# A change to a kernel

A Trainium2 kernel in Tile for eight cores. Each change is traced through the code before it is run; then its result is given, and at the end why.

## The inputs

From the reference program:

~~~python
kernel_name = 'mk_xattn_seq_d2_seqx_r4_8c29da'
~~~

The reference program's inputs, by name, type and shape, before any split over the cores:

~~~text
x: bfloat16 [2, 512, 320]
ctx_768: bfloat16 [2, 1024, 192]
L0_xattn_w_q: bfloat16 [320, 320]
L0_xattn_w_k: bfloat16 [192, 320]
L0_xattn_w_v: bfloat16 [192, 320]
L0_xattn_w_k_dis: bfloat16 [192, 320]
L0_xattn_w_v_dis: bfloat16 [192, 320]
L0_xattn_w_out: bfloat16 [320, 320]
L0_xattn_b_out: bfloat16 [320]
L1_xattn_Wq: bfloat16 [320, 320]
L1_xattn_Wk: bfloat16 [192, 320]
L1_xattn_Wv: bfloat16 [192, 320]
L1_xattn_Wo: bfloat16 [320, 320]
L1_xattn_bo: bfloat16 [320]
~~~

## The kernel

This version passes the check below.

~~~python
import contextlib
import concourse.bass as bass
from concourse import mybir
from concourse.kernels.custom_comms.operand import get_peer_info
from concourse.libnrt import PhysicalAddress, logical_to_physical_core_id
BF = mybir.dt.bfloat16
F32 = mybir.dt.float32
ALU = mybir.AluOpType
ACT = mybir.ActivationFunctionType
ET = mybir.EngineType
PS = bass.MemoryType.PSUM
EC = [(0, 112), (112, 112), (224, 96)]
SHIFT = 48.0
LOW, HIGH = 1e-33, 1e29
def input_shard_spec():
    return {
        "x": ("core_a", ("core_b", "hbm"), None),
        "ctx_768": ("core_a", None, None),
    }
def kernel(tc, ins, outs):
    nc = tc.nc
    out = outs[0]
    x, ctx = ins["x"], ins["ctx_768"]
    ctx0 = ctx[0, :, :]
    with (
        tc.tile_pool(name="const", bufs=1) as cp,
        tc.tile_pool(name="work", bufs=1) as wp,
        tc.tile_pool(name="pt", bufs=14) as ptp,
        tc.manual_schedule(),
        contextlib.ExitStack() as stack,
        contextlib.ExitStack() as kv_done,
    ):
        x_sb = cp.tile([128, 320], BF, name="x_sb")
        tok = cp.tile([128, 192], BF, name="tok")
        wq0 = cp.tile([112, 3, 320], BF, name="wq0")
        wkd = cp.tile([96, 2, 320], BF, name="wkd")
        wk0 = cp.tile([96, 2, 320], BF, name="wk0")
        wvd = cp.tile([96, 2, 320], BF, name="wvd")
        wv0 = cp.tile([96, 2, 320], BF, name="wv0")
        wout = cp.tile([80, 4, 320], BF, name="wout")
        ctx_sb = cp.tile([128, 2, 192], BF, name="ctx_sb")
        wk1 = cp.tile([96, 2, 384], BF, name="wk1")
        wq1 = cp.tile([112, 3, 384], BF, name="wq1")
        wv1 = cp.tile([96, 2, 320], BF, name="wv1")
        wo = cp.tile([128, 3, 320], BF, name="wo")
        b0 = cp.tile([128, 320], BF, name="b0")
        sel0 = cp.tile([128, 128], BF, name="sel0")
        k_sl = [cp.tile([128, 3, 256], BF, name=f"k{d}") for d in range(4)]
        v_sl = [cp.tile([128, 2, 20, 17], BF, name=f"v{d}") for d in range(4)]
        every = cp.tile([128, 8, 320], BF, name="every")
        kbd = cp.tile([80, 4, 2, 48], BF, name="kbd")
        vbd = cp.tile([80, 4, 2, 48], BF, name="vbd")
        def rows(eng, t, w):
            eng.dma_start(out=t[:, 0:2, 0:320], in_=w[0:224, :].rearrange("(c p) e -> p c e", p=112))
            eng.dma_start(out=t[0:96, 2, 0:320], in_=w[224:320, :])
        def dcs(eng, t, w):
            eng.dma_start(out=t[:, :, 0:320], in_=w[:, :].rearrange("(c p) e -> p c e", p=96))
        zero = cp.tile([128, 512], BF, name="zero")
        ones = cp.tile([128, 512], BF, name="ones")
        ot = cp.tile([128, 3, 128], BF, name="ot")
        eps = cp.tile([128, 512], BF, name="eps")
        tot = cp.tile([128, 2], BF, name="tot")
        ident = cp.tile([128, 128], BF, name="ident")
        nc.vector.memset(zero[:], 0.0)
        nc.vector.memset(tok[64:128, :], 0.0)
        nc.vector.memset(tok[32:64, :], 0.0)
        nc.vector.memset(b0[:], 0.0)
        nc.scalar.preload_act_table_set("natural_log_exp_and_others")
        quarter = nc.scalar.partition_id() % 4
        nc.scalar.dma_start(out=ctx_sb[:], in_=ctx0[bass.ds(quarter * 256, 256), :].rearrange("(p b) c -> p b c", b=2))
        nc.sync.dma_start(out=x_sb[:], in_=x[0, :, :])
        nc.gpsimd.dma_start(out=tok[0:32, :], in_=ctx0[0:32, :])
        nc.gpsimd.dma_start(out=tok[32:48, :], in_=ctx0[1008:1024, :])
        nc.gpsimd.memset(ident[:], 1.0)
        nc.gpsimd.affine_select(out=ident[:], in_=ident[:], compare_op=ALU.is_equal, fill=0.0, base=0,
                                pattern=[[-1, 128]], channel_multiplier=1)
        rows(nc.sync, wq0, ins["L0_xattn_w_q"])
        dcs(nc.sync, wkd, ins["L0_xattn_w_k_dis"])
        dcs(nc.sync, wk0, ins["L0_xattn_w_k"])
        dcs(nc.sync, wvd, ins["L0_xattn_w_v_dis"])
        dcs(nc.sync, wv0, ins["L0_xattn_w_v"])
        nc.sync.dma_start(out=wout[:], in_=ins["L0_xattn_w_out"][:, :].rearrange("(c p) e -> p c e", p=80))
        nc.sync.dma_start(out=b0[0:1, :], in_=ins["L0_xattn_b_out"][:].unsqueeze(0))
        nc.sync.dma_start(out=b0[1:2, :], in_=ins["L1_xattn_bo"][:].unsqueeze(0))
        dcs(nc.sync, wk1, ins["L1_xattn_Wk"])
        rows(nc.sync, wq1, ins["L1_xattn_Wq"])
        dcs(nc.sync, wv1, ins["L1_xattn_Wv"])
        mq = cp.tile([128, 8], F32, name="mq")
        nc.gpsimd.memset(mq[:], 1.0)
        nc.gpsimd.affine_select(out=mq[:], in_=mq[:], compare_op=ALU.is_ge, fill=0.0, base=0,
                                pattern=[[-16, 8]], channel_multiplier=1)
        nc.gpsimd.affine_select(out=mq[:], in_=mq[:], compare_op=ALU.is_ge, fill=0.0, base=15,
                                pattern=[[16, 8]], channel_multiplier=-1)
        mqp = cp.tile([128, 2], F32, name="mqp")
        mpar = cp.tile([80, 2], F32, name="mpar")
        nc.gpsimd.memset(mpar[:], 1.0)
        nc.gpsimd.affine_select(out=mpar[:, 1:2], in_=mpar[:, 1:2], compare_op=ALU.is_ge, fill=0.0, base=-40,
                                pattern=[[0, 1]], channel_multiplier=1)
        nc.gpsimd.affine_select(out=mpar[:, 0:1], in_=mpar[:, 0:1], compare_op=ALU.is_ge, fill=0.0, base=39,
                                pattern=[[0, 1]], channel_multiplier=-1)
        b16 = cp.tile([96, 6], BF, name="b16")
        nc.gpsimd.memset(b16[:], 2.0)
        nc.gpsimd.memset(b16[:, 2:3], 1.0)
        nc.gpsimd.memset(b16[:, 5:6], 1.0)
        nc.gpsimd.affine_select(out=b16[:], in_=b16[:], compare_op=ALU.is_ge, fill=0.0, base=0,
                                pattern=[[-16, 6]], channel_multiplier=1)
        nc.gpsimd.affine_select(out=b16[:], in_=b16[:], compare_op=ALU.is_ge, fill=0.0, base=15,
                                pattern=[[16, 6]], channel_multiplier=-1)
        nc.vector.memset(vbd[:, 2:4, :, :], 0.0)
        nc.vector.memset(ot[64:128, 0, :], 0.0)
        nc.vector.memset(wo[64:128, 0, :], 0.0)
        nc.gpsimd.memset(eps[:].bitcast(F32), 0.0)
        nc.gpsimd.memset(eps[0:1, 0:340].rearrange("p (h d) -> p h d", d=17)[:, :, 16:17], 1e-36)
        nc.vector.memset(ones[:], 1.0)
        nc.vector.memset(sel0[:], 0.0)
        nc.vector.memset(sel0[0:1, :], 1.0)
        nc.vector.memset(wk1[:, :, 320:384], 0.0)
        nc.vector.memset(wq1[:, :, 320:384], 0.0)
        nc.vector.memset(v_sl[0][:, :, :, 16:17], 1.0)
        def open_exchange():
            nonlocal kv
            nc.gpsimd.memset(every[:].rearrange("p r e -> p (r e)").bitcast(F32), 0.0)
            kv = kv_done.enter_context(tc.collective(
                replica_groups=[list(range(8))], sems=7,
                shared_outs=[t[:] for d in (1, 2, 3) for t in (k_sl[d], v_sl[d])] + [every[:]]))
            w1o = ins["L1_xattn_Wo"]
            nc.sync.dma_start(out=wo[0:64, 0, :], in_=w1o[0:64, :])
            nc.sync.dma_start(out=wo[:, 1:3, :], in_=w1o[64:320, :].rearrange("(c p) e -> p c e", p=128))
        kv = None
        xt = wp.tile([112, 3, 128], BF, name="xt")
        tokT = wp.tile([96, 2, 3, 16], BF, name="tokT")
        qt = wp.tile([80, 4, 128], BF, name="qt")
        e0t = wp.tile([96, 4, 128], BF, name="e0t")
        r0 = wp.tile([128, 4, 6], BF, name="r0")
        r16 = wp.tile([128, 4, 6, 16], BF, name="r16")
        p0 = wp.tile([96, 4, 128], BF, name="p0")
        vw = wp.tile([96, 4, 320], BF, name="vw")
        ctxT = wp.tile([96, 2, 256], BF, name="ctxT")
        x1t = wp.tile([112, 3, 128], BF, name="x1t")
        qp = wp.tile([128, 3, 2, 128], BF, name="qp")
        def q1_mm(ps, m):
            for j, (e0, n) in enumerate(EC):
                nc.tensor.matmul(ps, lhsT=wq1[0:n, j, m * 128:(m + 1) * 128], rhs=x1t[0:n, j, :],
                                 start=j == 0, stop=j == 2)
        psX = stack.enter_context(tc.tile_pool(name="psX", bufs=2, space=PS))
        def mbank(shape, dt=F32):
            return psX.tile(shape, dt, name="m", tag="m")
        with tc.tile_pool(name="psF", bufs=2, space=PS) as psF, tc.tile_pool(name="psG", bufs=4, space=PS) as psG:
            def fbank(shape, dt=F32):
                return psF.tile(shape, dt, name="f", tag="f")
            def bank(shape, dt=F32):
                return psG.tile(shape, dt, name="g", tag="g")
            junk = mbank([128, 512])
            def warm(n, cols=512):
                for _ in range(n):
                    nc.tensor.matmul(junk[:, 0:cols], lhsT=zero[:, 0:128], rhs=zero[:, 0:cols], start=True, stop=True)
            warm(4)
            for j, (e0, n) in enumerate(EC):
                xps = bank([112, 128], BF)
                nc.tensor.transpose(xps[0:n, :], x_sb[:, e0:e0 + n], ident[:])
                (nc.vector.tensor_copy if j == 1 else nc.scalar.copy)(xt[0:n, j, :], xps[0:n, :])
            nc.vector.reduce_sum(mqp[:], mq[:].rearrange("p (a k) -> p k a", k=2), axis=mybir.AxisListType.X)
            open_exchange()
            warm(2, 128)
            qps = [fbank([80, 2, 128]) for _ in range(2)]
            def q0_mm(j, ms):
                n = EC[j][1]
                for m in ms:
                    nc.tensor.matmul(qps[m // 2][:, m % 2, :], lhsT=wq0[0:n, j, m * 80:(m + 1) * 80], rhs=xt[0:n, j, :],
                                     start=j == 0 and m % 2 == 0, stop=j == 2 and m % 2 == 1, skip_group_check=True)
            q0_mm(0, range(4))
            tps = bank([96, 2, 128], BF)
            for c in range(2):
                nc.tensor.transpose(tps[:, c, :], tok[:, c * 96:(c + 1) * 96], ident[:])
            nc.vector.tensor_copy(tokT[:], tps[:, :, 0:48].rearrange("p c (s t) -> p c s t", t=16))
            q0_mm(1, range(4))
            def tok_mm(ps, w, ms, ts):
                for i, m in enumerate(ms):
                    for c in range(2):
                        nc.tensor.matmul(ps[:, i, ts, :], lhsT=w[:, c, m * 80:(m + 1) * 80], rhs=tokT[:, c, ts, :],
                                         start=c == 0, stop=c == 1)
            DIS, ANAT = slice(0, 3, 2), slice(1, 2)
            def tok_proj(wdis, wan, ms):
                ps = bank([80, 2, 3, 16])
                tok_mm(ps, wdis, ms, DIS)
                tok_mm(ps, wan, ms, ANAT)
                return ps
            def spread(eng, bd, hf, ps):
                ms = slice(2 * hf, 2 * hf + 2)
                ps = ps[:].rearrange("p m s t -> p m (s t)")
                if eng is nc.scalar:
                    nc.scalar.copy(bd[0:40, ms, 0, :], ps[0:40])
                    nc.scalar.mul(bd[:, ms, 1, :], ps, mpar[:, 1:2])
                else:
                    eng.tensor_tensor(bd[:, ms, :, :], ps.unsqueeze(2).broadcast_to([80, 2, 2, 48]),
                                      mpar[:].unsqueeze(1).unsqueeze(3).broadcast_to([80, 2, 2, 48]), op=ALU.mult)
            kps = [bank([80, 2, 3, 16]) for _ in range(2)]
            for hf in range(2):
                tok_mm(kps[hf], wkd, (2 * hf, 2 * hf + 1), DIS)
            for hf in range(2):
                q0_mm(2, (2 * hf, 2 * hf + 1))
                tok_mm(kps[hf], wk0, (2 * hf, 2 * hf + 1), ANAT)
                nc.scalar.copy(qt[:, 2 * hf:2 * hf + 2, :], qps[hf][:])
                spread(nc.vector, kbd, hf, kps[hf])
            del qps, kps
            cps = mbank([96, 2, 2, 128], BF)
            for c in range(2):
                for b in range(2):
                    nc.tensor.transpose(cps[:, c, b, :], ctx_sb[:, b, c * 96:(c + 1) * 96], ident[:])
            def s0_half(hf):
                s = fbank([96, 2, 128])
                for i in range(2):
                    m = 2 * hf + i
                    nc.tensor.matmul(s[:, i, :], lhsT=kbd[:, m, :, :], rhs=qt[:, m, :], start=True, stop=True)
                nc.scalar.activation(e0t[:, 2 * hf:2 * hf + 2, :], s[:], ACT.Exp, scale=float(40 ** -0.5))
            vps = tok_proj(wvd, wv0, (0, 1))
            s0_half(0)
            spread(nc.vector, vbd, 0, vps)
            vps = tok_proj(wvd, wv0, (2, 3))
            s0_half(1)
            spread(nc.vector, vbd, 1, vps)
            del vps
            def k1_chunks(ms, bank=bank):
                ps = bank([128, len(ms), 256])
                for i, m in enumerate(ms):
                    for c in range(2):
                        nc.tensor.matmul(ps[:, i, :], lhsT=wk1[:, c, m * 128:(m + 1) * 128], rhs=ctxT[:, c, :],
                                         start=c == 0, stop=c == 1)
                return lambda: nc.scalar.copy(k_sl[0][:, ms[0]:ms[0] + len(ms), :], ps[:])
            def vw_block(m):
                ps = bank([96, 320])
                nc.tensor.matmul(ps[:], lhsT=vbd[:, m, :, :], rhs=wout[:, m, :], start=True, stop=True)
                nc.scalar.copy(vw[:, m, :], ps[:])
            lps = mbank([128, 4, 6])
            def l_half(hf):
                l = lps[:, 2 * hf:2 * hf + 2, :]
                for i in range(2):
                    nc.tensor.matmul(l[:, i, :], lhsT=e0t[:, 2 * hf + i, :], rhs=b16[:], start=True, stop=True)
                with nc.allow_low_precision("bf16 softmax normaliser"):
                    nc.vector.reciprocal(r0[:, 2 * hf:2 * hf + 2, :], l)
                nc.vector.tensor_copy(r16[:, 2 * hf:2 * hf + 2, :, :],
                                      r0[:, 2 * hf:2 * hf + 2, :].unsqueeze(3).broadcast_to([128, 2, 6, 16]))
            def x1_mm(lhs, rhs, first=False, last=False):
                for j in (0, 2, 1):
                    e0, n = EC[j]
                    nc.tensor.matmul(x1ps[1][:] if j == 1 else x1ps[0][0:n, j // 2, :], lhsT=lhs(e0, n), rhs=rhs,
                                     start=first and j != 2, stop=last and j != 0, skip_group_check=True)
            def rb_half(hf, bank=bank):
                rb = bank([96, 2, 128])
                for i in range(2):
                    nc.tensor.matmul(rb[:, i, :], lhsT=r16[:, 2 * hf + i, :, :], rhs=ident[:], start=True, stop=True)
                for ms in (slice(0, 2),) if hf == 0 else (slice(2, 3), slice(3, 4)):
                    nc.vector.tensor_tensor(p0[:, ms, :], e0t[:, ms, :], rb[:, ms.start - 2 * hf:ms.stop - 2 * hf, :],
                                            op=ALU.mult)
            vw_block(0)
            l_half(0)
            vw_block(1)
            vw_block(2)
            l_half(1)
            vw_block(3)
            nc.scalar.copy(ctxT[:], cps[:].rearrange("p c b k -> p c (b k)"))
            x1ps = [fbank([112, 2, 128]), fbank([112, 128])]
            rb_half(0)
            x1_mm(lambda e0, n: x_sb[:, e0:e0 + n], ident[:], first=True)
            rb_half(1)
            x1_mm(lambda e0, n: b0[:, e0:e0 + n], sel0[:])
            del cps, lps
            for m in range(4):
                x1_mm(lambda e0, n: vw[:, m, e0:e0 + n], p0[:, m, :], last=m == 3)
            nc.vector.tensor_copy(x1t[:, 0, :], x1ps[0][:, 0, :])
            nc.scalar.copy(x1t[:, 1, :], x1ps[1][:])
            nc.vector.tensor_copy(x1t[0:96, 2, :], x1ps[0][0:96, 1, :])
            k1_chunks((0,), mbank)()
            k1_chunks((1,), bank)()
            def q_out(ps, ms):
                for m in ms:
                    nc.vector.tensor_tensor(qp[:, m, :, :], ps[:, m - ms[0], :].unsqueeze(1).broadcast_to([128, 2, 128]),
                                            mqp[:].unsqueeze(2).broadcast_to([128, 2, 128]), op=ALU.mult)
            q1 = [mbank([128, 1, 128]), mbank([128, 2, 128])]
            q1_mm(q1[0][:, 0, :], 0)
            k1_chunks((2,), bank)()
            for m in (1, 2):
                q1_mm(q1[1][:, m - 1, :], m)
            q_out(q1[0], (0,))
            q_out(q1[1], (1, 2))
        def pa_of(arm, r):
            root = arm.logical - arm.logical % 8
            return PhysicalAddress.from_phys(
                logical_to_physical_core_id(root + r, arm.node_id_4, trn_type="TRN2"), node_id=arm.node_id_4)
        def send(cc, arm, r, dst, src, sem):
            peer = get_peer_info(arm.pa, pa_of(arm, r))
            cc.remote_dma(dst, src, remote_sem=sem, pid=peer.peer_pid, routing_id=peer.peer_routing_id,
                          dma_engine_mask=peer.peer_dma_mask)
        def arrivals(arm, src, dst):
            return bin(get_peer_info(pa_of(arm, src), pa_of(arm, dst)).peer_dma_mask).count("1")
        def exchange(i):
            sl = (k_sl, v_sl)[i]
            inc = set()
            for arm in tc.SwitchCoreId([ET.Pool], n=128):
                rank = arm.logical % 8
                for d in (1, 2, 3):
                    to = rank // 4 * 4 + (rank + d) % 4
                    send(kv, arm, to, sl[d][:], sl[0][:], kv.sems[3 * i + d - 1])
                    inc.add(arrivals(arm, rank, to))
            (inc,) = inc
            for d in (1, 2, 3):
                kv.wait_inc(kv.sems[3 * i + d - 1], inc, acquire=[sl[d][:]])
        exchange(0)
        flag = wp.tile([1, 1], mybir.dt.int32, name="flag")
        def count_safe(c, recip):
            parts, n = recip.shape
            safe = wp.tile([128, n], F32, name=f"safe{c}")
            nc.vector.tensor_scalar(safe[0:parts, :], recip, LOW, None, op0=ALU.is_ge)
            with nc.allow_low_precision("a count up to 256"):
                nc.vector.scalar_tensor_tensor(out=safe[0:parts, :], in0=recip, scalar=HIGH, in1=safe[0:parts, :],
                                               op0=ALU.is_le, op1=ALU.mult, accum_out=tot[0:parts, c:c + 1])
        with tc.tile_pool(name="psS", bufs=2, space=PS, reuse_waits="tile") as psS:
            def v1_block(b):
                ps = mbank([128, 320])
                for c in range(2):
                    nc.tensor.matmul(ps[:], lhsT=ctxT[:, c, b * 128:(b + 1) * 128], rhs=wv1[:, c, :],
                                     start=c == 0, stop=c == 1)
                nc.vector.tensor_copy(v_sl[0][:, b, :, 0:16], ps[:].rearrange("p (h d) -> p h d", d=16))
            fin = []
            def fin_mm(i, lhs, w, first=False, last=False):
                nc.tensor.matmul(fin[i], lhsT=lhs, rhs=w[:, 160 * i:160 * i + 160], start=first, stop=last,
                                 skip_group_check=True)
            def residual(i, part):
                lhs, w = ([(ident[:], x_sb), (ones[:, 0:128], b0)] + [(p0[:, m, :], vw[:, m, :]) for m in range(4)])[part]
                fin_mm(i, lhs, w, first=i == 1 and part == 0)
            o = None
            def open_o():
                nonlocal o
                bank = mbank([128, 512])
                nc.tensor.matmul(bank[:], lhsT=sel0[:], rhs=eps[:], start=True, stop=False, skip_group_check=True)
                o = bank[:, 0:340].rearrange("p (h d) -> p h d", d=17)
                fin.append(bank[:, 340:500])
            side = [
                [lambda: v1_block(0)],
                [lambda: v1_block(1), lambda: exchange(1), open_o],
                [],
                [],
            ] + [[lambda part=part: residual(0, part)] for part in range(6)]
            side[3].append(lambda: count_safe(0, r0[:].rearrange("p m g -> p (m g)")))
            units = [(f, d) for d in (0, 1) for f in range(10)] + [
                (2, 2), (0, 2), (1, 2), (3, 2), (0, 3), (1, 3), (2, 3), (3, 3), (4, 2), (5, 2), (4, 3), (5, 3), (6, 2),
                (6, 3), (7, 2), (7, 3), (8, 2), (9, 2), (8, 3), (9, 3)]
            o_bf = wp.tile([128, 20, 16], BF, name="o_bf")
            rl = wp.tile([128, 20], F32, name="rl")
            och = [(0, 64), (64, 128), (192, 128)]
            left = [8] * 5
            post = []
            def flip(ch):
                c0, n = och[ch]
                t = mbank([128, 128], BF)
                nc.tensor.transpose(t[0:n, :], o_bf[:].rearrange("p h d -> p (h d)")[:, c0:c0 + n], ident[:])
                nc.vector.tensor_copy(ot[0:n, ch, :], t[0:n, :])
            def finish_group(g):
                hs = slice(4 * g, 4 * g + 4)
                nc.vector.reciprocal(rl[:, hs], o[:, hs, 16])
                nc.vector.tensor_tensor(o_bf[:, hs, :], o[:, hs, 0:16],
                                        rl[:, hs].unsqueeze(2).broadcast_to([128, 4, 16]), op=ALU.mult)
            def pv(limit):
                for _ in range(min(limit, len(pend))):
                    f, d, p = pend.pop(0)
                    for b in range(2):
                        for par in range(2):
                            nc.tensor.matmul(o[:, 2 * f + par, :], lhsT=p[:, b, par, :], rhs=v_sl[d][:, b, 2 * f + par, :],
                                             start=False, stop=False, skip_group_check=True)
                    left[f // 2] -= 1
                    if left[f // 2] == 0:
                        finish_group(f // 2)
                        if f // 2 in (0, 2):
                            post.append((f // 4, t + 1))
            sizes = [3] * 13 + [1]
            pend, late = [], []
            pos = 0
            for t, n in enumerate(sizes):
                us = units[pos:pos + n]
                pos += n
                s = psS.tile([128, 3, 2, 2, 128], F32, name="s", tag="s")
                for b in range(2):
                    for i, (f, d) in enumerate(us):
                        rs = slice(32 * (f % 4), 32 * (f % 4) + 32)
                        nc.tensor.matmul(s[:, i, b, :, :], lhsT=k_sl[d][rs, f // 4, b * 128:(b + 1) * 128],
                                         rhs=qp[rs, f // 4, :, :], start=True, stop=True,
                                         tile_position=(32 * (f % 4), 0))
                p = ptp.tile([128, 3, 2, 2, 128], BF, name="p")
                nc.scalar.activation(p[:, 0:n, :, :, :], s[:, 0:n, :, :, :], ACT.Exp, scale=0.25, bias=-SHIFT)
                while post and post[0][1] <= t:
                    flip(post.pop(0)[0])
                if t > 2:
                    pv(6)
                for f in side[t] if t < len(side) else ():
                    f()
                pend.extend(late)
                late = [(f, d, p[:, i, :, :, :]) for i, (f, d) in enumerate(us)]
            fin1 = psS.tile([128, 3, 512], F32, name="fin", tag="s")
            fin.append(fin1[:, 0, 0:160])
            for part in range(6):
                residual(1, part)
            while pend:
                pv(6)
            for ch, _ in post:
                flip(ch)
            for i in range(2):
                for ch in range(2):
                    fin_mm(i, ot[:, ch, :], wo[:, ch, :])
            pend.extend(late)
            pv(6)
            nc.tensor.matmul(fin1[:, 1, 0:128], lhsT=o_bf[:, 12:20, :], rhs=ident[:], start=True, stop=True)
            count_safe(1, rl[:])
            nc.vector.tensor_copy(ot[:, 2, :], fin1[:, 1, 0:128])
            for i in range(2):
                fin_mm(i, ot[:, 2, :], wo[:, 2, :], last=True)
            total = psS.tile([128, 3, 512], F32, name="total", tag="s")
            for c in range(2):
                nc.tensor.matmul(total[0:1, 0, 0:1], lhsT=tot[:, c:c + 1], rhs=ones[:, 0:1], start=c == 0, stop=c == 1)
            mine = wp.tile([128, 320], BF, name="mine")
            nc.vector.tensor_scalar(flag[:], total[0:1, 0, 0:1], 128 * 44 - 0.5, None, op0=ALU.is_lt)
            nc.vector.tensor_copy(mine[:, 0:160], fin[0])
            nc.scalar.copy(mine[:, 160:320], fin[1])
        fixed = wp.tile([128, 320], BF, name="fixed")
        def flag_on(*engines):
            return nc.values_load(flag[:], engines=engines, min_val=0, max_val=1,
                                  skip_runtime_bounds_check_because="it is the result of a comparison")
        with (
            tc.If(flag_on(ET.PE, ET.Activation, ET.DVE) != 0),
            tc.tile_pool(name="safe", bufs=1) as sp,
            tc.tile_pool(name="psA", bufs=1, space=PS) as psA,
            tc.tile_pool(name="psB", bufs=2, space=PS) as psB,
        ):
            def tmp(shape, dt=F32):
                return psB.tile(shape, dt, name="b", tag="b")
            sc = tmp([128, 24, 16])
            for m in range(4):
                nc.tensor.matmul(sc[:, 6 * m:6 * m + 6, :], lhsT=qt[:, m, :], rhs=kbd[:, m, :, :], start=True, stop=True)
            m0 = sp.tile([128, 24], F32, name="m0")
            e0 = sp.tile([128, 24, 16], F32, name="e0")
            pq = sp.tile([128, 24, 16], BF, name="pq")
            gate = sp.tile([128, 8, 3], F32, name="gate")
            nc.vector.memset(gate[:], 0.5)
            nc.vector.memset(gate[:, :, 2:3], 1.0)
            nc.vector.reduce_max(m0[:], sc[:], axis=mybir.AxisListType.X)
            nc.vector.tensor_tensor(e0[:], sc[:], m0[:].unsqueeze(2).broadcast_to([128, 24, 16]), op=ALU.subtract)
            nc.scalar.activation(e0[:], e0[:], ACT.Exp, scale=float(40 ** -0.5))
            nc.vector.reduce_sum(m0[:], e0[:], axis=mybir.AxisListType.X)
            nc.vector.reciprocal(m0[:], m0[:])
            nc.vector.tensor_tensor(m0[:], m0[:], gate[:].rearrange("p h g -> p (h g)"), op=ALU.mult)
            nc.vector.tensor_tensor(pq[:], e0[:], m0[:].unsqueeze(2).broadcast_to([128, 24, 16]), op=ALU.mult)
            p0s = sp.tile([96, 4, 128], BF, name="p0s")
            for m in range(4):
                t = tmp([96, 128], BF)
                nc.tensor.transpose(t[:], pq[:, 6 * m:6 * m + 6, :].rearrange("p g t -> p (g t)"), ident[:])
                nc.vector.tensor_copy(p0s[:, m, :], t[:])
            x1s = sp.tile([112, 3, 128], BF, name="x1s")
            for j, (c0, n) in enumerate(EC):
                t = tmp([112, 128])
                nc.tensor.matmul(t[0:n, :], lhsT=x_sb[:, c0:c0 + n], rhs=ident[:], start=True, stop=False)
                nc.tensor.matmul(t[0:n, :], lhsT=b0[:, c0:c0 + n], rhs=sel0[:], start=False, stop=False)
                for m in range(4):
                    nc.tensor.matmul(t[0:n, :], lhsT=vw[:, m, c0:c0 + n], rhs=p0s[:, m, :], start=False, stop=m == 3)
                nc.vector.tensor_copy(x1s[0:n, j, :], t[0:n, :])
            qs = sp.tile([128, 8, 128], BF, name="qs")
            pr = sp.tile([128, 8, 128], BF, name="pr")
            prT = sp.tile([128, 8, 128], BF, name="prT")
            top = sp.tile([128, 1], F32, name="top")
            os = sp.tile([128, 20, 16], BF, name="os")
            ots = sp.tile([128, 3, 128], BF, name="ots")
            nc.vector.memset(ots[64:128, 0, :], 0.0)
            o = psA.tile([128, 20, 17], F32, name="o")
            for h in range(20):
                if h % 8 == 0:
                    q = tmp([128, 128])
                    for j, (c0, n) in enumerate(EC):
                        nc.tensor.matmul(q[:], lhsT=wq1[0:n, j, h * 16:h * 16 + 128], rhs=x1s[0:n, j, :],
                                         start=j == 0, stop=j == 2)
                    nc.vector.tensor_tensor(qs[:], q[:].unsqueeze(1).broadcast_to([128, 8, 128]),
                                            mq[:].unsqueeze(2).broadcast_to([128, 8, 128]), op=ALU.mult)
                sc = psA.tile([128, 4, 256], F32, name="sc")
                for d in range(4):
                    nc.tensor.matmul(sc[:, d, :], lhsT=qs[:, h % 8, :], rhs=k_sl[d][:, h // 8, :], start=True, stop=True)
                nc.vector.reduce_max(top[:], sc[:].rearrange("p d k -> p (d k)"), axis=mybir.AxisListType.X)
                nc.vector.tensor_scalar(top[:], top[:], -0.25, None, op0=ALU.mult)
                nc.scalar.activation(pr[:].rearrange("p b k -> p (b k)"), sc[:].rearrange("p d k -> p (d k)"), ACT.Exp,
                                     scale=0.25, bias=top[:])
                t = tmp([128, 8, 128], BF)
                for b in range(8):
                    nc.tensor.transpose(t[:, b, :], pr[:, b, :], ident[:])
                nc.vector.tensor_copy(prT[:], t[:])
                for b in range(8):
                    nc.tensor.matmul(o[:, h, :], lhsT=prT[:, b, :], rhs=v_sl[b // 2][:, b % 2, h, :],
                                     start=h == 0 and b == 0, stop=b == 7, skip_group_check=True)
            rs = sp.tile([128, 20], F32, name="rs")
            nc.vector.reciprocal(rs[:], o[:, :, 16])
            nc.vector.tensor_tensor(os[:], o[:, :, 0:16], rs[:].unsqueeze(2).broadcast_to([128, 20, 16]), op=ALU.mult)
            for ch, (c0, n) in enumerate(och):
                t = tmp([128, 128], BF)
                nc.tensor.transpose(t[0:n, :], os[:].rearrange("p h d -> p (h d)")[:, c0:c0 + n], ident[:])
                nc.vector.tensor_copy(ots[0:n, ch, :], t[0:n, :])
            y = tmp([128, 320])
            nc.tensor.matmul(y[:], lhsT=ident[:], rhs=x_sb[:], start=True, stop=False)
            nc.tensor.matmul(y[:], lhsT=ones[:, 0:128], rhs=b0[:], start=False, stop=False)
            for m in range(4):
                nc.tensor.matmul(y[:], lhsT=p0s[:, m, :], rhs=vw[:, m, :], start=False, stop=False)
            for ch in range(3):
                nc.tensor.matmul(y[:], lhsT=ots[:, ch, :], rhs=wo[:, ch, :], start=False, stop=ch == 2)
            nc.vector.tensor_copy(fixed[:], y[:])
        out_v = out.rearrange("b (r p) e -> p (b r) e", p=128)
        for arm in tc.SwitchCoreId([ET.Pool], n=128):
            rank = arm.logical % 8
            with tc.If(flag_on(ET.Pool) != 0):
                nc.gpsimd.tensor_copy(mine[:], fixed[:])
            if rank == 0:
                kv.wait_inc(kv.sems[6], sum(arrivals(arm, r, 0) for r in range(1, 8)), acquire=[every[:]])
            else:
                send(kv, arm, 0, every[:, rank, :], mine[:], kv.sems[6])
        kv_done.close()
        nc.sync.dma_start(out=out_v[:, 0, :], in_=mine[:])
        nc.scalar.dma_start(out=out_v[:, 1:8, :], in_=every[:, 1:8, :])
~~~

## The check

Each version is built for the chip and then run in the instruction-level simulator with its race detector on. The run must end, and the outputs must be finite and agree with the reference within bounds. A version can fail by a data race, a semaphore race, a deadlock, NaN or inf, wrong values, a read of memory that it has not written, or a refusal by the build. The simulator fills memory that was never written with NaN and refuses most reads of bytes that still belong to an earlier tile. Tile gives a tile its slot at its first write; tiles of one tag take their slots in the order in which the code first writes them, while other ready work may be reordered; a deadlock over slots is found when the kernel is built.

## Change 1, to the kernel above

~~~diff
--- before.py
+++ after.py
@@ -341,18 +341,23 @@
                 [],
                 [],
             ] + [[lambda part=part: residual(0, part)] for part in range(6)]
+            side += [[]] * (12 - len(side))
+            def open_fin1():
+                fin.append(mbank([128, 160])[:])
+            side += [[open_fin1] + [lambda part=part: residual(1, part) for part in range(3)],
+                     [lambda part=part: residual(1, part) for part in range(3, 6)]]
             side[3].append(lambda: count_safe(0, r0[:].rearrange("p m g -> p (m g)")))
             units = [(f, d) for d in (0, 1) for f in range(10)] + [
                 (2, 2), (0, 2), (1, 2), (3, 2), (0, 3), (1, 3), (2, 3), (3, 3), (4, 2), (5, 2), (4, 3), (5, 3), (6, 2),
-                (6, 3), (7, 2), (7, 3), (8, 2), (9, 2), (8, 3), (9, 3)]
+                (6, 3), (7, 2), (8, 2), (7, 3), (8, 3), (9, 2), (9, 3)]
             o_bf = wp.tile([128, 20, 16], BF, name="o_bf")
             rl = wp.tile([128, 20], F32, name="rl")
             och = [(0, 64), (64, 128), (192, 128)]
             left = [8] * 5
             post = []
-            def flip(ch):
+            def flip(ch, t=None):
                 c0, n = och[ch]
-                t = mbank([128, 128], BF)
+                t = mbank([128, 128], BF) if t is None else t
                 nc.tensor.transpose(t[0:n, :], o_bf[:].rearrange("p h d -> p (h d)")[:, c0:c0 + n], ident[:])
                 nc.vector.tensor_copy(ot[0:n, ch, :], t[0:n, :])
             def finish_group(g):
@@ -372,6 +377,7 @@
                         finish_group(f // 2)
                         if f // 2 in (0, 2):
                             post.append((f // 4, t + 1))
+                        break
             sizes = [3] * 13 + [1]
             pend, late = [], []
             pos = 0
@@ -387,30 +393,31 @@
                                          tile_position=(32 * (f % 4), 0))
                 p = ptp.tile([128, 3, 2, 2, 128], BF, name="p")
                 nc.scalar.activation(p[:, 0:n, :, :, :], s[:, 0:n, :, :, :], ACT.Exp, scale=0.25, bias=-SHIFT)
-                while post and post[0][1] <= t:
-                    flip(post.pop(0)[0])
+                if post and post[0] == (0, t):
+                    flip(0)
+                    post.pop(0)
                 if t > 2:
                     pv(6)
                 for f in side[t] if t < len(side) else ():
                     f()
                 pend.extend(late)
                 late = [(f, d, p[:, i, :, :, :]) for i, (f, d) in enumerate(us)]
-            fin1 = psS.tile([128, 3, 512], F32, name="fin", tag="s")
-            fin.append(fin1[:, 0, 0:160])
-            for part in range(6):
-                residual(1, part)
+            for i in range(2):
+                fin_mm(i, ot[:, 0, :], wo[:, 0, :])
+            fin1 = psS.tile([128, 3, 1024], BF, name="fin", tag="s")
             while pend:
                 pv(6)
-            for ch, _ in post:
-                flip(ch)
+                if (1, t + 1) in post:
+                    post.clear()
+                    flip(1, fin1[:, 0, 0:128])
+            pend.extend(late)
+            while pend:
+                pv(6)
             for i in range(2):
-                for ch in range(2):
-                    fin_mm(i, ot[:, ch, :], wo[:, ch, :])
-            pend.extend(late)
-            pv(6)
-            nc.tensor.matmul(fin1[:, 1, 0:128], lhsT=o_bf[:, 12:20, :], rhs=ident[:], start=True, stop=True)
+                fin_mm(i, ot[:, 1, :], wo[:, 1, :])
+            nc.tensor.matmul(fin1[:, 1, 0:256].bitcast(F32), lhsT=o_bf[:, 12:20, :], rhs=ident[:], start=True, stop=True)
             count_safe(1, rl[:])
-            nc.vector.tensor_copy(ot[:, 2, :], fin1[:, 1, 0:128])
+            nc.vector.tensor_copy(ot[:, 2, :], fin1[:, 1, 0:256].bitcast(F32))
             for i in range(2):
                 fin_mm(i, ot[:, 2, :], wo[:, 2, :], last=True)
             total = psS.tile([128, 3, 512], F32, name="total", tag="s")
~~~

### Trace

**Step 1. Hunks in order.**
- `side` is padded to 12 entries and gains entries 12 and 13. `open_fin1` takes an `mbank` tile (pool `psX`, tag `m`, 2 slots) of `[128, 160]` F32, and the six `residual(1, part)` calls move into the loop.
- The tail of `units` is permuted to `(7, 2), (8, 2), (7, 3), (8, 3), (9, 2), (9, 3)`.
- `flip` accepts an optional target tile `t`.
- `pv` gains a `break` inside `if left[f // 2] == 0`.
- In the loop, `while post and post[0][1] <= t` becomes `if post and post[0] == (0, t)`, so only channel 0 is flipped there.
- In the tail, `fin_mm` on `ot[:, 0, :]` comes first. `fin1` is now a BF tile in `psS`, tag `s`. Channel 1 is flipped only under `if (1, t + 1) in post`. The `late` units drain in a loop, then `ot[:, 1, :]` is multiplied. The last transpose target is a bitcast slice.

**Step 2. Length and indexing of `side`.** The original list has 4 + 6 = 10 entries. Padding gives 12, and two more give 14. `sizes` has 13 + 1 = 14 entries, so t runs from 0 to 13 and every entry is reached. Could the shared `[[]] * 2` be mutated? Only `side[3].append` mutates an entry, and entry 3 is its own literal. `fin.append` runs in `open_o` at t = 1, then in `open_fin1` at t = 12, so `fin[0]` and `fin[1]` are in the right order. The first use of `fin[1]` is part 0 at t = 12, directly after the append.

**Step 3. Units.** The permuted tail still holds f = 7, 8, 9 with d = 2 and 3, once each. Numbering from 0: 24 is (0,3), 25 is (1,3), 26 is (2,3), 27 is (3,3), 28 to 31 are (4,2), (5,2), (4,3), (5,3), 32 and 33 are f = 6, 34 is (7,2), 35 is (8,2), 36 is (7,3), 37 is (8,3), 38 and 39 are f = 9. Each group has 8 units. The last ones are group 0 at 25, group 1 at 27, group 2 at 31, group 3 at 36 and group 4 at 39.

**Step 4. `pv` by hand.** At step t, `pend.extend(late)` has already added the units of steps 0 to t − 2, so 3(t − 1) units are available in all.
- t = 3: 6 available, 6 popped.
- t = 4: 9 available, 3 popped. This continues to t = 9: 24 available, 24 done.
- t = 10: 27 available. Units 24 and 25 are popped; `left[0]` reaches 0, `post.append((0, 11))`, break. Done 26.
- t = 11: `post[0] == (0, 11)` holds, so `flip(0)` runs and the entry is popped. 30 are available; units 26 and 27 are popped, group 1 finishes (no `post` entry, since 1 is not in `(0, 2)`), break. Done 28.
- t = 12: 33 available. Units 28 to 31 are popped; `left[2]` reaches 0 and `post.append((f // 4, t + 1))` with f = 5 appends `(1, 13)`. Break. Done 32.
- t = 13: `post[0]` is `(1, 13)`, which is not `(0, 13)`, so nothing is flipped. 36 are available; units 32 to 35 are popped and no group completes. Done 36. Then units 36, 37, 38 join `pend`, and `late` is unit 39.

**Step 5. Does the tail pick up channel 1?** After the loop, t stays 13. `flip` has its own local `t`, and no tail statement rebinds the outer one. The first `while pend` trip pops unit 36; group 3 completes and breaks, adding no entry because 3 is not in `(0, 2)`. The test is `(1, t + 1) in post`, that is `(1, 14) in [(1, 13)]`, which is false. The second trip pops 37 and 38 and finishes nothing; the test is false again. The second loop, after `pend.extend(late)`, pops 39, finishes group 4 (f // 2 = 4, no entry), and contains no flip at all. So `flip(1, fin1[:, 0, 0:128])` is never executed.

Could the `break` shift group 2 into the tail? It leaves 28 to 32 in `pend` at t = 12, five units under the limit of 6, and 31 is among the first four. No.

**Step 6. Who else writes `ot[:, 1, :]`?** The printed writers of `ot` are `nc.vector.memset(ot[64:128, 0, :], 0.0)` (chunk 0), `flip(0)` into `ot[0:64, 0, :]`, and `nc.vector.tensor_copy(ot[:, 2, :], ...)`. None touches chunk 1. It is read by `fin_mm(i, ot[:, 1, :], wo[:, 1, :])` for i = 0 and 1, as a full 128 × 128 stationary operand. `ot` comes from `const` with its own name and bufs = 1, so those bytes hold no other tile's data. They were never written, and the simulator's fill there is NaN. The products would enter `fin[0]` and `fin[1]`, which are copied to `mine`. The unwritten read comes first.

**Step 7. Slots of tag `m`.** Order of first writes: `v1_block(0)`, `v1_block(1)`, the `o` bank, `flip(0)` at t = 11, then `fin[1]` at t = 12. `o` keeps one slot to the end; `flip(0)` uses the other and frees it after its copy into `ot[0:64, 0, :]`. `fin[1]` then holds it with no later `m` request, since a channel 1 flip would use `fin1`. No cycle over slots arises.

**Step 8. Accumulation bits.** `residual(1, 0)` issues `start=True` in the bank of `fin[1]`, which is separate from `o`'s bank. The Trainium skill's PSUM page says that such a first matmul clears the bits over the whole 2 KiB bank in the written quadrants, so a shared bank would have been damaged; here `open_fin1` has its own bank. `fin[0]` relies on `open_o`'s start across all 512 columns, where `eps` columns 340 to 500 are zero, so that seed is harmless.

**Step 9. `fin1` shape.** `[128, 3, 1024]` BF is 6144 bytes per partition, three banks, as the `s` tiles are. `fin1[:, 1, 0:256].bitcast(F32)` gives 128 F32 columns in bank 1, 512 bytes at an aligned start. The matmul writes it in F32, and VectorE may read PSUM; legal on both engines.

**Step 10. Weighing.** The slot order, the bank use and the shapes close. One fault is met on every schedule, because Python decides it while the instructions are traced: the entry `(1, 13)` is tested against `(1, 14)`, the flip of channel 1 is dropped, and `ot[:, 1, :]` is read unwritten. The forecast is a failure by a read of never-written memory, with NaN as the rival label for the same fault.

Verdict before the run: it reads memory that it has not written, or goes out of bounds (chance of passing: 3 in 100).

### Result

The version read memory that it had not written, or went out of bounds.

~~~text
concourse.bass_interp.WorkerFailure: Worker process crashed during simulation: 1 (exit code 1), 3 (exit code 1), 4 (exit code 1), 5 (exit code 1), 6 (exit code 1), 7 (exit code 1), 8 (exit code 1)
Worker 1 raised RuntimeError: Attempt to read data for sbuf tensor ot_133 (id: 34) accessed memory that's uninitialized
(The other workers' errors are in this exception's `raised`, and on stderr.)
~~~

## Trying a fix

Step 5 found this fault: `(1, t + 1) in post` asks for `(1, 14)`, but the entry is `(1, 13)`. The message's uninitialized `ot_133` is `ot`, whose chunk 1 has no other writer. A repair can make the tail test match the entry, leaving the append that `flip(0)` relies on.

~~~diff
--- before.py
+++ after.py
@@ -408,5 +408,5 @@
             while pend:
                 pv(6)
-                if (1, t + 1) in post:
+                if (1, t) in post:
                     post.clear()
                     flip(1, fin1[:, 0, 0:128])
~~~

In the tail t is 13, so the test matches after unit 36 and channel 1 is flipped once. Groups 1 and 2, its heads 4 to 11, are finished by then. The newly reached transpose writes BF into bank 0 of `fin1`; the later F32 product uses bank 1. Its slot waits for the step 12 exponential, with no cycle. The remaining risk is a hidden fault in the BF view or its F32 bitcast. Chance of passing: 90 in 100.

The patched version passed the check.

The run confirms that the flip in the tail, with `fin1` as its target, gives outputs within bounds; the patched version was not run on a chip. The patch cures the fault, because the missing transpose and copy now exist. It gives up no part of the change. `if post:` at the same place would do as well, since `(1, 13)` is the only entry left there. No run tested the other hunks alone.

## Why change 1 failed

The deciding rule, no read of never-written memory, comes from the check and the message. Before the change, `while post and post[0][1] <= t` in the loop and `for ch, _ in post` in the tail flipped whatever was stored, so no entry could be missed. The code shows that a chip would be harmed too (not run): leftover SBUF bytes would enter `mine` in place of attention columns 64 to 191.

The trace in hindsight. The forecast was right. Step 5 decided it, on the entry that step 4 supplies, and step 6 shows that the chunk has no other writer; these three hold.

The result settles the doubt between an unwritten read and NaN as the first report. The patched version keeps the slots, banks and bitcast of steps 7 to 9, so its pass supports their closing, in the simulator only.

To carry over. When a change replaces an unconditional flush of a Python work list by an exact match on a stored step number, run the loop to its last value and check that every stored entry still matches before its result is read.
